# A change to a kernel

A Trainium2 kernel in raw Bass. Each change is traced through the code before it is run; then its result is given, and at the end why.

## The inputs

From the reference program:

~~~python
kernel_name = 'mk_seq_postln_d1_jaxref_r4_234f24'
~~~

The reference program's inputs, by name, type and shape:

~~~text
L0_attn_x: float32 [8, 512, 256]
L0_attn_Wq: float32 [256, 256]
L0_attn_Wk: float32 [256, 256]
L0_attn_Wv: float32 [256, 512]
L0_attn_Wg: float32 [256, 512]
L0_attn_Wo: float32 [512, 256]
L0_attn_gn_weight: float32 [128]
L0_ffn_w_gate: int32 [768, 256]
L0_ffn_w_up: int32 [768, 256]
L0_ffn_w_down: int32 [256, 768]
~~~

## The kernel

This version passes the check below. Parts that the changes do not touch are left out, as marked.

~~~python
from contextlib import ExitStack
import numpy as np
import concourse.bass as bass
from concourse import mybir
F32 = mybir.dt.float32
F32R = mybir.dt.float32r
I32 = mybir.dt.int32
ALU = mybir.AluOpType
ACT = mybir.ActivationFunctionType
P = 128
D = 256
KD = D // P
H = 4
DK = 64
DV = 128
V = H * DV
HID = 768
HB = HID // P
SEQ = 512
TS = SEQ // P
# ... lines 21 to 26 left out
NATURAL = 2 * TS
def rope_tables():
# ... lines 29 to 36 left out
    full = full.reshape(TS, P, 2, 2 * H, DK // 2).transpose(1, 0, 2, 3, 4)
# ... lines 38 to 46 left out
def build_block(nc, xT, x, w_proj, w_o, gn, w_ffn, rope, rope_by_row, out):
    tokens = x.shape[0]
    NT = tokens // P
    NSEQ = NT // TS
    LAST = NT + DOWN_LAG + 2
    FIRST_LOOP = 3
    with ExitStack() as ctx:
# ... lines 54 to 68 left out
        state = sb("state", [P, 2, DV])
# ... lines 70 to 73 left out
        rope_sb = sb("rope_sb", [P, TS, 2, 2 * H, DK // 2])
# ... lines 75 to 92 left out
        qkT = sb("qkT", [P, 4, P])
# ... lines 94 to 139 left out
        b_state = bank("b_state")
# ... lines 141 to 144 left out
        rope_in = [sem(f"rope_in{t}") for t in range(TS)]
# ... lines 146 to 162 left out
        o_done, state_done = sem("o_done"), sem("state_done")
        state_half, state_kept = sem("state_half"), sem("state_kept")
        squared, ms_ready, rms_ready, y_ready = sem("squared"), sem("ms_ready"), sem("rms_ready"), sem("y_ready")
        yT_done, yT_high, yT_split = sem("yT_done"), sem("yT_high"), sem("yT_split")
        wo_done, z1_ready, z1_stats, z1_moments = sem("wo_done"), sem("z1_ready"), sem("z1_stats"), sem("z1_moments")
        z1_var, z1_rstd, x1_ready = sem("z1_var"), sem("z1_rstd"), sem("x1_ready")
        x1T_done, x1T_high, x1T_split = sem("x1T_done"), sem("x1T_high"), sem("x1T_split")
        x1_kept = sem("x1_kept")
        ffn_done = [sem(f"ffn_done{j}") for j in range(3)]
        silu_done = [sem(f"silu_done{j}") for j in range(3)]
        h_ready = [sem(f"h_ready{j}") for j in range(3)]
        h_high = [sem(f"h_high{j}") for j in range(3)]
        h_split = [sem(f"h_split{j}") for j in range(3)]
        down_done, z2_ready, z2_stats, z2_moments = sem("down_done"), sem("z2_ready"), sem("z2_stats"), sem("z2_moments")
        z2_var, z2_rstd, x2_ready = sem("z2_var"), sem("z2_rstd"), sem("x2_ready")
        stored = [sem(f"stored{r}") for r in range(2)]
        def half(h):
            return slice((h % 2) * DK, (h % 2 + 1) * DK)
        def head_bank(n, a):
            return b_ffn[a] if is_slot(n, 1) else b_head[a]
        def update_bank(s, t, j):
            return b_state[:, 0:2 * DV] if j == 0 else x1_bank(s, t)[:, 256:256 + 2 * DV]
        def scores_of(n, h):
            return head_bank(n, h % 2)[:, (h // 2) * P:(h // 2 + 1) * P]
        def o_of(n, h):
            return head_bank(n, h % 2)[:, 256 + (h // 2) * DV:256 + (h // 2 + 1) * DV]
        def exists(n, lo=0):
            return not isinstance(n, int) or lo <= n < NT
        def is_slot(s, n):
            return isinstance(s, int) and s == n
        def ffn_slot(s):
# ... lines 194 to 199 stand in the diff
            return isinstance(s, int) and s <= DOWN_LAG
        def natural(s):
            return isinstance(s, int) and s < NATURAL
        def q_block(t):
            return ((t + 1) // 2 % 2, 0) if t % 2 else (t // 2, 1)
        def gate_first(s, t):
            return not natural(s) and t != 1
        def has_q(s, t):
            return t % 2 == 0 or exists(s + 1)
        def qk_bank(s, t):
            return row_bank(t, 0 if natural(s) else 2)
        def v_bank(s, t):
            if not natural(s):
                return row_bank(t, 0)
            return b_ffn[1] if is_slot(s, 0) else row_bank(t, 1 if without_down(s) else 2)
        def g_bank(s, t):
            return b_ffn[0] if is_slot(s, 0) else row_bank(t, 3)
        def wo_bank(s, t):
            return b_rows[1] if is_slot(s, NT) else b_rows[0] if is_slot(s, NT + 1) else row_bank(t, 4)
        def down_bank(s, t):
            if isinstance(s, int) and s >= NT - 1:
                return b_rows[(1, 0, 1, 0, 1, 0, 1)[s - NT + 1]]
            return row_bank(t + 1, 1)
        def x1_bank(s, t):
            return b_state if isinstance(s, int) and s >= NT else b_ffn[(3 * t) % 2]
        def walk_and_drain(eng, slot, drain):
            for s in range(FIRST_LOOP * TS):
                slot(s, s // TS, s % TS, s + 2 < NT)
            with eng.Fori(FIRST_LOOP, NSEQ - 1) as q:
                for t in range(TS):
                    slot(TS * q + t, q, t, True)
            for s in range(NT - TS, NT):
                slot(s, s // TS, s % TS, s + 2 < NT)
            drain()
        def back(q, t, lag):
            d = t - lag
            return q + d // TS, d % TS
        block = ctx.enter_context(nc.Block())
        @block.sync
        def _(sp):
# ... lines 240 to 269 left out
            def slot(s, q, t):
                ring = t // 2
                pair = 2 * q + t // 2 + 2
                if natural(s) and t % 2 == 1 and not is_slot(s, 1):
                    sp.wait_ge(xT_split, s + 1)
                    load_xT(pair, ring)
                if not natural(s) and t % 2 == 0 and (not isinstance(s, int) or 2 * pair < NT):
# ... lines 277 to 279 left out
                if t % 2 == 0 and exists(m) and (not isinstance(s, int) or m + 4 < NT):
# ... lines 281 to 288 left out
            def drain():
                for s in range(NT, LAST):
                    slot(s, s // TS, s % TS)
# ... lines 292 to 295 left out
        def _(pe):
# ... lines 297 to 308 left out
            def split_product(dst, stat, mov, begun=False, more=False, last_waits=None):
                n = len(stat)
                for i in range(n):
# ... lines 312 to 314 left out
                    for j, (a, b) in enumerate(passes):
                        if last_waits and i == n - 1 and j == len(passes) - 1:
                            last_waits()
                        mm = pe.matmul(dst, a, b, start=(i == 0 and j == 0 and not begun),
                                       stop=(i == n - 1 and j == len(passes) - 1 and not more),
                                   skip_group_check=begun or more)
                return mm
            def projection_passes(dst, stat, mov, whole):
# ... lines 323 to 325 left out
                for i in range(whole):
                    a, b = passes[i]
                    pe.matmul(dst[:], a, b, start=i == 0, stop=False, skip_group_check=True)
                for c, cols in enumerate((slice(0, 256), slice(256, 512))):
                    for i in range(whole, n):
                        a, b = passes[i]
                        mm = pe.matmul(dst[:, cols], a, b[:, cols], start=c == 0 and i == 0, stop=i == n - 1,
                                       skip_group_check=True)
                return mm
            def turn_qk(s, q, t):
                if exists(s):
                    pe.wait_ge(rotated, s + 1)
                    wait_bank(s, 1, turn_stages)
                    for b in range(0 if natural(s) else 2, 4):
                        mm = pe.transpose(b_turn[:, b * P:(b + 1) * P], qk[:, t % 2, b * P:(b + 1) * P], ident[:])
                    mm.then_inc(qkT_done, 1)
            def project(s, q, t, c, done):
# ... lines 343 to 347 left out
                if c == (0 if natural(s) else 1):
                    pe.wait_ge(xT_split, s + 1)
                if is_slot(s, 0):
                    pass
                elif without_down(s):
# ... lines 353 to 356 left out
                    elif c == 1:
# ... lines 358 to 360 left out
                elif natural(s):
# ... lines 362 to 365 left out
                if is_slot(s, 0):
                    for k in range(KD):
                        pe.wait_ge(wp_high, KD * c + k + 1)
                        pe.matmul(dst[:], stat[k][0], mov[k][0], start=k == 0, stop=False, skip_group_check=True)
                        pe.matmul(dst[:], stat[k][1], mov[k][0], start=False, stop=False, skip_group_check=True)
                        pe.wait_ge(wp_split, KD * c + k + 1)
                        mm = pe.matmul(dst[:], stat[k][0], mov[k][1], start=False, stop=k == KD - 1,
                                       skip_group_check=True)
                elif is_slot(s, 1) or c == 2 and natural(s) and s <= FFN_LAG:
                    mm = split_product(dst[:], stat, mov)
                else:
                    mm = projection_passes(dst, stat, mov, (2, 0, 3)[c] if natural(s) else (None, 2, 3)[c])
                mm.then_inc(done, 1)
# ... lines 379 to 383 left out
            def keys_and_queries(s, q, t, last_waits=None):
# ... lines 385 to 390 left out
                stat = [(xT_hi[:, ring, k, at:at + P], xT_lo[:, ring, k, at:at + P]) for k in range(KD)]
                mov = [(wp_hi[:, 0, k, 256:512], wp_lo[:, 0, k, 256:512]) for k in range(KD)]
                only_k = not has_q(s, t)
                mm = split_product(dst[:, 256:512], stat, mov, last_waits=last_waits if only_k else None)
                if has_q(s, t):
                    mm = query_block(dst, *q_block(t), None if is_slot(s, NATURAL) else last_waits)
                mm.then_inc(qk_done, 1)
                if is_slot(s, NATURAL):
                    pe.wait_ge(qkT_kept, s)
                    query_block(b_turn, 0, 0, last_waits).then_inc(q_first_done, 1)
            def free_heads(s, q, t):
                n, (qn, tn) = s - 1, back(q, t, 1)
                if not exists(n):
                    return
                pe.wait_ge(qkT_kept, n + 1)
                if is_slot(n, 2):
                    pe.wait_ge(y_ready, 1)
                elif exists(n - 1) and not is_slot(n, 1):
                    pe.wait_ge(masked, n)
                    pe.wait_ge(y_ready, n)
                if not natural(n):
                    pe.wait_ge(q_rotated, s - 8 if tn % 2 else s - 7)
                if tn > 0:
                    pe.wait_ge(state_kept, states_to(qn, tn - 1))
                elif exists(n - 2):
# ... lines 416 to 423 stand in the diff
                        return qkT[half(h), h // 2]
                    return qT[half(h), tn // 2, h // 2, (tn % 2) * P:(tn % 2 + 1) * P]
                n, (qn, tn) = s - 1, back(q, t, 1)
                if exists(n):
                    if natural(s):
# ... lines 429 to 450 stand in the diff
                if exists(n):
                    pe.wait_ge(x1_ready, n + 1)
                    if isinstance(s, int) and s >= NT:
                        pe.wait_ge(state_kept, 3 * NSEQ)
                        pe.wait_ge(x1T_split, n)
                    elif ffn_slot(s - 1):
                        pe.wait_ge(h_ready[1], s - FFN_LAG)
                    else:
                        pe.wait_ge(y_ready, 2)
                    dst = x1_bank(s, t)
                    for k in range(KD):
                        mm = pe.transpose(dst[:, k * P:(k + 1) * P], x1[:, tn, k * P:(k + 1) * P], ident[:])
                    mm.then_inc(x1T_done, 1)
            def retain(s, q, t):
                n, (qn, tn) = s - 1, back(q, t, 1)
                if not exists(n):
                    return
                pe.wait_ge(masked, n + 1)
                pe.wait_ge(v_copied, n + 1)
                for h in range(H):
                    mm = pe.matmul(o_of(n, h), attn[:, h, :], v_sb[:, tn % 2, h * DV:(h + 1) * DV],
                                   start=False, stop=True, skip_group_check=True)
                mm.then_inc(o_done, 1)
# ... lines 474 to 485 stand in the diff
                                for h in (2 * pr, 2 * pr + 1):
                                    mm = pe.matmul(update_bank(s, t, j)[half(h), pr * DV:(pr + 1) * DV],
                                                   qk[half(j), tn % 2, 256 + h * DK:256 + (h + 1) * DK],
                                                   v_sb[half(j), tn % 2, h * DV:(h + 1) * DV],
                                                   start=pr == 0, stop=True, skip_group_check=True)
                    mm.then_inc(state_done, 1)
            def turn_y(s, q, t):
                n = s - 2
                if exists(n):
                    pe.wait_ge(y_ready, n + 1)
                    wait_bank(s, 0, turn_stages)
                    if is_slot(s, NATURAL):
                        pe.wait_ge(q_first_copied, 1)
                    for h in range(H):
                        mm = pe.transpose(b_turn[:, h * P:(h + 1) * P], y[:, h * P:(h + 1) * P], ident[:])
                    mm.then_inc(yT_done, 1)
            def gate_up_block(s, q, t, j, wide, last_waits=None):
                if not ffn_slot(s):
                    return
                f, ring = s - FFN_LAG, ((t - FFN_LAG) // 2) % 2
# ... lines 506 to 513 stand in the diff
                    pe.wait_ge(h_ready[j + 1], f)
                mov = [(x1T_hi[:, ring, k, :], x1T_lo[:, ring, k, :]) for k in range(KD)]
                for kind in range(2):
                    stat = [(gate_up(wf_hi, k, kind, hb), gate_up(wf_lo, k, kind, hb) if wide else None)
                            for k in range(KD)]
                    mm = split_product(dst[:, kind * 256:(kind + 1) * 256], stat, mov,
                                       last_waits=last_waits if kind == 1 else None)
                mm.then_inc(ffn_done[j], 1)
            def attention_out(s, q, t):
                n = s - 2
                if exists(n):
                    pe.wait_ge(yT_split, n + 1)
                    if is_slot(s, 2):
                        pe.wait_ge(wo_split, 1)
                    if without_down(s):
                        pe.wait_ge(rot_parts, s + 1)
                    elif is_slot(s, NT) or is_slot(s, NT + 1):
                        pe.wait_ge(z2_ready, s - DOWN_LAG)
                    else:
                        wait_bank(s, 4, first_row_stages if natural(s) else row_stages)
                    stat = [(yT_hi[:, h * P:(h + 1) * P], yT_lo[:, h * P:(h + 1) * P]) for h in range(H)]
                    mov = [(wo_hi[:, h, :], wo_lo[:, h, :]) for h in range(H)]
                    split_product(wo_bank(s, t)[:, 0:D], stat, mov).then_inc(wo_done, 1)
            def down(s, q, t, wide, parts=(0, 1, 2), free=None):
                n = s - DOWN_LAG
                if not exists(n):
# ... lines 540 to 546 left out
                for j in parts:
# ... lines 548 to 550 left out
                    mm = split_product(down_bank(s, t)[:, 0:D], stat, mov, j > 0, j < 2)
                if 2 in parts:
                    mm.then_inc(down_done, 1)
# ... lines 554 to 557 left out
            def warm(n):
                for _ in range(n):
                    pe.matmul(b_state[:], ones[:], attn[:].rearrange("p a b -> p (a b)"), start=True, stop=True)
            def first_projection(s, q, t):
                if natural(s):
# ... lines 563 to 565 left out
                if is_slot(s, 1):
                    turn_qk(0, 0, 0)
            def to_projections(s, q, t, wide):
# ... lines 569 to 571 left out
                if natural(s) and not is_slot(s, FFN_LAG + 1):
                    project(s, q, t, 1, v_done)
                elif not natural(s) and not gate_first(s, t):
                    keys_and_queries(s, q, t)
                if is_slot(s, 0):
# ... lines 577 to 581 left out
                else:
                    gate_up_block(s - 1, q1, t1, 2, wide, None if natural(s) else heads_free)
# ... lines 584 to 588 left out
            def to_outputs(s, q, t):
                if isinstance(s, int) and s <= FFN_LAG:
# ... lines 591 to 595 left out
                if not is_slot(s, 0):
                    turn_qk(s, q, t)
            def slot(s, q, t, wide):
                if is_slot(s, FFN_LAG + 1):
# ... lines 600 to 642 left out
            def rest(wide):
                for s in range(FFN_LAG + 1, FIRST_LOOP * TS):
                    slot(s, s // TS, s % TS, wide)
                with pe.Fori(FIRST_LOOP, NSEQ - 1) as q:
                    for t in range(TS):
                        slot(TS * q + t, q, t, wide)
                for s in range(NT - TS, NT):
                    slot(s, s // TS, s % TS, wide)
# ... lines 651 to 654 left out
            for s in range(FFN_LAG + 1):
                first_projection(s, s // TS, s % TS)
                to_projections(s, s // TS, s % TS, False)
                to_outputs(s, s // TS, s % TS)
            s = FFN_LAG + 1
            first_projection(s, s // TS, s % TS)
            sum_wide()
            project(s, s // TS, s % TS, 1, v_done)
# ... lines 663 to 669 left out
        def _(act):
            def split_xT(s, q, t):
# ... lines 672 to 675 left out
                act.copy(xT_hi[:, ring, :, at:at + P], xT_raw[:, ring, :, at:at + P]).then_inc(xT_high, 1)
            def keep_qk(s, q, t):
                n = s - 1
                if exists(n):
# ... lines 680 to 682 left out
                    first = 0 if natural(n) else 2
                    act.copy(qkT[:, first:4], b_turn[:, first * P:512].rearrange("p (b n) -> p b n", n=P)).then_inc(
                        qkT_kept, 1)
            def turn_quarters(dst, src, a):
                low, high = slice(a * DK, a * DK + DK // 2), slice(a * DK + DK // 2, (a + 1) * DK)
                act.copy(dst[low], src[high, 0:256])
                return act.copy(dst[high], src[low, 0:256])
            def turn_q(s, q, t, a):
                if exists(s) and has_q(s, t):
                    if a == 0:
                        act.wait_ge(q_cosines, s - NATURAL + 1)
                        if not is_slot(s, NATURAL):
# ... lines 695 to 698 left out
            def copy_first_q():
                act.wait_ge(q_first_done, 1)
                act.copy(q_first[:], b_turn[:, 0:256]).then_inc(q_first_copied, 1)
# ... lines 702 to 705 left out
            def keep_x1(s, q, t):
                n, tn = s - 4, back(q, t, 4)[1]
                if exists(n):
                    act.wait_ge(x1_ready, n + 1)
                    if is_slot(s, FFN_LAG):
# ... lines 711 to 713 left out
                    act.copy(x1_late[:, tn, :], x1[:, tn, :]).then_inc(x1_kept, 1)
            def copy_v(s, q, t):
                if exists(s):
                    act.wait_ge(v_done, s + 1)
                    if exists(s - 2):
                        act.wait_ge(o_done, s - 1)
                        act.wait_ge(state_done, states_to(*back(q, t, 2)))
                    act.copy(v_sb[:, t % 2], v_bank(s, t)[:]).then_inc(v_copied, 1)
            def split_x1T(s, q, t):
                n = s - X1T_LAG
                if exists(n):
                    ring, at = ((t - 3) // 2) % 2, ((t - 3) % 2) * P
                    act.wait_ge(x1T_done, n + 1)
                    if exists(n - 4):
                        act.wait_ge(ffn_done[2], n - 2 if (t - 3) % 2 == 0 else n - 3)
                    act.copy(x1T_hi[:, ring, :, at:at + P],
                             x1_bank(s, t)[:, 0:KD * P].rearrange("p (k n) -> p k n", k=KD)).then_inc(x1T_high, 1)
            def gate_v(s, q, t):
                if exists(s):
                    act.wait_ge(g_done, s + 1)
                    if exists(s - 2):
                        act.wait_ge(y_ready, s - 1)
                    act.activation(g_sb[:, t % 2], g_bank(s, t)[:], ACT.Silu).then_inc(g_gated, 1)
            def split_y(s, q, t):
                n = s - 2
                if exists(n):
                    act.wait_ge(yT_done, n + 1)
                    if exists(n - 1):
                        act.wait_ge(wo_done, n)
                    act.copy(yT_hi[:], b_turn[:]).then_inc(yT_high, 1)
            def mean_squares(s, q, t):
                n, tn = s - 1, back(q, t, 1)[1]
                if exists(n):
                    act.wait_ge(o_done, n + 1)
                    if exists(n - 2):
                        act.wait_ge(ms_ready, n - 1)
                    for h in range(H):
                        if h > 0 or exists(n - 1):
# ... lines 752 to 762 stand in the diff
                u, f = (3 * t + j) % 2, s - FFN_LAG
                act.wait_ge(ffn_done[j], f + 1)
                if j == 2:
                    act.wait_ge(h_ready[0], f + 1)
                elif exists(f - 1):
                    act.wait_ge(h_ready[j + 1], f)
                act.activation(act_g[:, u], b_ffn[u][:, 0:256], ACT.Silu, scale=SCALE).then_inc(silu_done[j], 1)
            def split_h(s, t, j):
                if not ffn_slot(s):
                    return
                hb, u, f = 3 * (t % 2) + j, (3 * t + j) % 2, s - FFN_LAG
                act.wait_ge(h_ready[j], f + 1)
                if exists(f - 4):
                    act.wait_ge(down_done, f - 2 if t % 2 == 0 else f - 3)
                act.copy(h_hi[:, ((t - FFN_LAG) // 2) % 2, hb], h_full[:, u]).then_inc(h_high[j], 1)
            def split_ffn(c):
                act.wait_ge(wf_in[c], 16)
                act.copy(wf_hi[:, ffn_kept(c)], wf_int[:, ffn_part(c)]).then_inc(wf_high, 1)
            def sum_low_ffn(c):
                act.wait_ge(wf_split, c + 1)
                act.activation(wf_int[:, ffn_part(c)].bitcast(F32), wf_lo[:, ffn_kept(c)].bitcast(F32), ACT.Square,
                               accum_out=wide_rows[:, c:c + 1]).then_inc(low_squared, 1)
            act.wait_ge(filled, 1)
            act.activation(silu_first[:], half_neg[:, 0:1], ACT.Silu)
            split_xT(0, 0, 0)
            split_xT(1, 0, 1)
            for c in range(3):
                for k in range(KD):
                    act.wait_ge(wp_in[KD * c + k], 16)
                    act.copy(wp_hi[:, c, k], wp_raw[:, c, k]).then_inc(wp_high, 1)
            def steady_slot(s, q, t):
                prev = (s - 1, *back(q, t, 1))
# ... lines 795 to 801 stand in the diff
                keep_x1(s, q, t)
                if is_slot(s, NATURAL):
                    split_xT(s + 2, *back(q, t, -2))
                if gate_first(s, t):
                    gate(s - 1, t - 1, 2)
                if exists(s + 3):
                    split_xT(s + 3, *back(q, t, -3))
                if not gate_first(s, t):
                    gate(s - 1, t - 1, 2)
                if is_slot(s, NATURAL):
                    copy_first_q()
                turn_q(s, q, t, 0)
                split_x1T(s, q, t)
                split_y(s, q, t)
                turn_q(s, q, t, 1)
                split_h(s - 1, t - 1, 2)
                gate_v(s, q, t)
                gate(s, t, 0)
                if is_slot(s, NATURAL):
                    turn_first_q()
            def early_slot(s, q, t):
                prev = (s - 1, *back(q, t, 1))
                if s == 0:
                    copy_v(s, q, t)
                    gate_v(s, q, t)
# ... lines 827 to 833 stand in the diff
                copy_v(s, q, t)
                if s == 1 or s == 2:
                    split_ffn(s - 1)
                if s == 4:
                    sum_low_ffn(3)
                split_x1T(s, q, t)
                split_y(s, q, t)
                if s == 2 or s == 3:
                    split_ffn(2 * s - 2)
                gate_v(s, q, t)
                if s == 4:
                    sum_low_ffn(4)
                mean_squares(s, q, t)
                if s == 2 or s == 3:
                    split_ffn(2 * s - 1)
                if s == 2 or s == 3:
                    sum_low_ffn(s - 2)
                if s == 4:
                    sum_low_ffn(5)
                    keep_x1(s, q, t)
            def first_ffn_slot(s, q, t):
                keep_qk(s, q, t)
                copy_v(s, q, t)
                gate(s - 1, t - 1, 0)
                split_xT(s + 2, *back(q, t, -2))
                gate(s - 1, t - 1, 1)
                split_h(s - 1, t - 1, 0)
                keep_x1(s, q, t)
                gate(s - 1, t - 1, 2)
                split_h(s - 1, t - 1, 1)
                split_x1T(s, q, t)
                split_y(s, q, t)
                split_h(s - 1, t - 1, 2)
                gate_v(s, q, t)
                gate(s, t, 0)
            def slot(s, q, t, ahead):
                prev = (s - 1, *back(q, t, 1))
                if not natural(s):
                    steady_slot(s, q, t)
                    return
                if s <= FFN_LAG:
                    early_slot(s, q, t)
                    return
                if s == FFN_LAG + 1:
                    first_ffn_slot(s, q, t)
# ... lines 879 to 885 stand in the diff
                split_h(s - 1, t - 1, 1)
                split_xT(s + 2, *back(q, t, -2))
                copy_v(s, q, t)
                gate(s - 1, t - 1, 2)
                split_x1T(s, q, t)
                split_y(s, q, t)
                split_h(s - 1, t - 1, 2)
                gate_v(s, q, t)
                gate(s, t, 0)
            def drain():
# ... lines 896 to 902 stand in the diff
                split_h(NT - 1, -1, 1)
                gate(NT - 1, -1, 2)
                split_x1T(*at(0))
                split_y(*at(0))
                split_h(NT - 1, -1, 2)
                keep_x1(*at(1))
                mean_squares(*at(0))
                gate(NT, 0, 0)
                split_h(NT, 0, 0)
                gate(NT, 0, 1)
                gate(NT, 0, 2)
                split_h(NT, 0, 1)
                split_y(*at(1))
                split_h(NT, 0, 2)
                gate(NT + 1, 1, 0)
                split_h(NT + 1, 1, 0)
                gate(NT + 1, 1, 1)
                split_x1T(*at(1))
                split_h(NT + 1, 1, 1)
                keep_x1(*at(2))
                gate(NT + 1, 1, 2)
                split_h(NT + 1, 1, 2)
                split_x1T(*at(2))
                keep_x1(*at(3))
                for t in (2, 3):
# ... lines 928 to 932 left out
        def _(dve):
# ... lines 934 to 960 left out
            def rotate_cos(s, q, t):
                if exists(s):
                    dve.wait_ge(qk_done, s + 1)
                    if isinstance(s, int) and s < TS:
# ... lines 965 to 975 left out
            def rotate(s, q, t):
                if exists(s):
# ... lines 978 to 980 left out
                    if exists(s - 2):
                        dve.wait_ge(qkT_done, s - 1)
                        dve.wait_ge(state_done, states_to(*back(q, t, 2)))
# ... lines 984 to 987 left out
            def rotate_k(s, q, t):
                if exists(s):
                    dve.wait_ge(qk_done, s + 1)
                    dve.wait_ge(rotated, s)
                    if not is_slot(s, NATURAL):
# ... lines 993 to 999 left out
            def rotate_q(s, q, t):
                if exists(s) and has_q(s, t):
                    pair, block = q_block(t)
                    if is_slot(s, NATURAL) or is_slot(s, NATURAL + 1):
# ... lines 1004 to 1007 left out
            def sum_k(s, q, t):
                if exists(s):
                    if has_q(s, t):
                        dve.wait_ge(k_parts, s - NATURAL + 1)
# ... lines 1012 to 1014 left out
                    dve.wait_ge(state_done, states_to(*back(q, t, 2)))
# ... lines 1016 to 1020 left out
            def finish_q(s, q, t):
                if not natural(s) and has_q(s, t):
# ... lines 1023 to 1026 left out
                    dve.wait_ge(q_parts, 1 if is_slot(s, NATURAL) else s - 6)
                    if not (isinstance(s, int) and s < NATURAL + 3):
# ... lines 1029 to 1038 left out
            def hidden(s, t, j):
                if not ffn_slot(s):
# ... lines 1041 to 1043 left out
                if j == 0 and ffn_slot(s) and not (isinstance(s, int) and s >= NT):
# ... lines 1045 to 1047 left out
                elif exists(f - 1):
# ... lines 1049 to 1059 left out
            def norm_2(s, q, t):
                n, (qn, tn) = s - DOWN_LAG - 1, back(q, t, DOWN_LAG + 1)
                r = tn % 2
                if exists(n):
                    dve.wait_ge(z2_rstd, n + 1)
                    if exists(n - 2):
                        dve.wait_ge(stored[r], 16 * (2 * qn + tn // 2))
                    dve.tensor_scalar(x2[:, r, :], z2[:, r, :], mv2[:, r, 0:1], rs2[:, r, 0:1], ALU.subtract,
                                      ALU.mult).then_inc(x2_ready, 1)
            def mask(s, q, t):
                n = s - 1
                if exists(n):
                    dve.wait_ge(scores_done, n + 1)
                    if is_slot(s, 1):
                        dve.wait_ge(consts, 1)
                    if exists(n - 1):
                        dve.wait_ge(o_done, n)
                    by_half = attn[:].rearrange("p (c a) n -> p a c n", a=2)
                    for a in range(2):
                        last = dve.tensor_tensor(by_half[:, a], head_bank(n, a)[:, 0:256].rearrange("p (c n) -> p c n", c=2),
                                                 causal[:].unsqueeze(1).broadcast_to((P, 2, P)), ALU.mult)
                    last.then_inc(masked, 1)
            def split_x1T(s, q, t):
                n = s - X1T_LAG
                if exists(n):
                    ring, at = ((t - 3) // 2) % 2, ((t - 3) % 2) * P
                    dve.wait_ge(x1T_high, n + 1)
                    dve.tensor_tensor(x1T_lo[:, ring, :, at:at + P],
                                      x1_bank(s, t)[:, 0:KD * P].rearrange("p (k n) -> p k n", k=KD),
                                      x1T_hi[:, ring, :, at:at + P].bitcast(F32), ALU.subtract).then_inc(x1T_split, 1)
            def split_y(s, q, t):
                n = s - 2
                if exists(n):
                    dve.wait_ge(yT_high, n + 1)
# ... lines 1094 to 1100 stand in the diff
                        dve.tensor_copy(flat, update_bank(s, t, 1)).then_inc(state_half, 1)
                    else:
# ... lines 1103 to 1111 stand in the diff
                if exists(n):
                    dve.wait_ge(rms_ready, n + 1)
                    dve.wait_ge(g_gated, n + 1)
                    if exists(n - 1):
                        dve.wait_ge(yT_done, n)
                    for h in range(H):
                        cols = slice(h * DV, (h + 1) * DV)
                        last = dve.scalar_tensor_tensor(y[:, cols], o_of(n, h), rms[:, tn % 2, h:h + 1],
                                                        g_sb[:, tn % 2, cols], ALU.mult, ALU.mult)
                    last.then_inc(y_ready, 1)
            def residual_1(s, q, t):
                n, (qn, tn) = s - 2, back(q, t, 2)
                if exists(n):
                    dve.wait_ge(wo_done, n + 1)
                    dve.wait_ge(x_in[tn // 2], 16 * (qn + 1))
                    if exists(n - 1):
                        dve.wait_ge(x1_ready, n)
                    dve.tensor_tensor(z1[:], wo_bank(s, t)[:, 0:D], x_sb[:, tn, :], ALU.add).then_inc(z1_ready, 1)
                    dve.wait_ge(z1_ready, n + 1)
                    dve.bn_stats(st1[:], z1[:]).then_inc(z1_stats, 1)
            def moments_1(n, waited=False):
                if exists(n):
                    if not waited:
                        dve.wait_ge(z1_stats, n + 1)
                    dve.bn_aggr(mv1[:], st1[:]).then_inc(z1_moments, 1)
            def residual_2(s, q, t):
# ... lines 1138 to 1153 left out
            def steady_slot(s, q, t):
                prev = (s - 1, *back(q, t, 1))
                norm_2(*prev)
                if is_slot(s, NATURAL + 1):
                    finish_first_q()
                norm_1(s, q, t)
                if not is_slot(s, NATURAL + 1):
                    finish_q(*prev)
                gated_output(*prev)
                hidden(s - 1, t - 1, 1)
                residual_2(*prev)
                stats_2(*prev)
# ... lines 1166 to 1169 left out
                moments_2(s - DOWN_LAG - 1, back(q, t, DOWN_LAG + 1)[1], waited=has_q(s, t))
                if not gate_first(s, t):
                    hidden(s - 1, t - 1, 2)
                mask(s, q, t)
                split_x1T(s, q, t)
                add_lower(s, q, t)
                split_y(s, q, t)
                sum_k(s, q, t)
                add_upper(s, q, t)
                if is_slot(s, NATURAL):
                    finish_q(s, q, t)
                residual_1(s, q, t)
                hidden(s, t, 0)
                moments_1(s - 2, waited=True)
            def early_slot(s, q, t):
                prev = (s - 1, *back(q, t, 1))
                if s < 3:
                    norm_1(s, q, t)
                    rotate_cos(s, q, t)
                    rotate_sin(s, q, t)
                    gated_output(*prev)
                else:
                    gated_output(*prev)
                    norm_1(s, q, t)
                    rotate_cos(s, q, t)
                    rotate_sin(s, q, t)
# ... lines 1196 to 1207 stand in the diff
                    split_ffn(2 * s - 2)
                if s == 4:
                    split_ffn(5)
                residual_1(s, q, t)
                moments_1(s - 2)
            def first_ffn_slot(s, q, t):
                prev = (s - 1, *back(q, t, 1))
                tell_wide()
                gated_output(*prev)
                norm_1(s, q, t)
                rotate_cos(s, q, t)
                hidden(s - 1, t - 1, 0)
                rotate_sin(s, q, t)
                hidden(s - 1, t - 1, 1)
# ... lines 1222 to 1229 stand in the diff
            def slot(s, q, t):
                prev = (s - 1, *back(q, t, 1))
                if not natural(s):
                    steady_slot(s, q, t)
                    return
                if s <= FFN_LAG:
                    early_slot(s, q, t)
                    return
                if s == FFN_LAG + 1:
                    first_ffn_slot(s, q, t)
                    return
                norm_2(*prev)
                norm_1(s, q, t)
                rotate_cos(s, q, t)
                rotate_sin(s, q, t)
                gated_output(*prev)
                hidden(s - 1, t - 1, 1)
                residual_2(*prev)
                stats_2(*prev)
                rotate(s, q, t)
                moments_2(s - DOWN_LAG - 1, back(q, t, DOWN_LAG + 1)[1], waited=True)
# ... lines 1251 to 1257 stand in the diff
            def drain():
                at = lambda t: (NT + t, NSEQ, t)
                def sum_2(t):
                    residual_2(*at(t))
                    stats_2(*at(t))
                    moments_2(NT + t - DOWN_LAG, back(NSEQ, t, DOWN_LAG)[1])
                norm_2(*at(-1))
                norm_1(*at(0))
                gated_output(*at(-1))
                hidden(NT - 1, -1, 1)
                sum_2(-1)
                hidden(NT - 1, -1, 2)
                mask(*at(0))
                split_x1T(*at(0))
                split_y(*at(0))
                norm_2(*at(0))
                hidden(NT, 0, 0)
                residual_1(*at(0))
                gated_output(*at(0))
                hidden(NT, 0, 1)
                hidden(NT, 0, 2)
                residual_2(*at(0))
                split_y(*at(1))
                moments_1(NT - 2)
                stats_2(*at(0))
# ... lines 1283 to 1288 left out
                split_x1T(*at(1))
# ... lines 1290 to 1293 left out
                split_x1T(*at(2))
# ... lines 1295 to 1310 left out
        def _(pool):
# ... lines 1312 to 1327 left out
            def split_h(s, t, j):
                if not ffn_slot(s):
# ... lines 1330 to 1335 left out
            def rms_norm(s, q, t):
                n, tn = s - 1, back(q, t, 1)[1]
                if exists(n):
                    pool.wait_ge(squared, 4 * n + 4)
                    if exists(n - 2):
                        pool.wait_ge(y_ready, n - 1)
# ... lines 1342 to 1362 left out
            def steady_slot(s, q, t):
                prev = (s - 1, *back(q, t, 1))
                inv_std_1(*prev)
                rms_norm(*prev)
                split_h(s - 1, t - 1, 0)
                split_h(s - 1, t - 1, 1)
                if is_slot(s, NATURAL):
# ... lines 1370 to 1374 left out
            def slot(s, q, t, ahead):
                if not natural(s):
# ... lines 1377 to 1389 left out
                if is_slot(s, 0):
# ... lines 1391 to 1448 left out
~~~

## The check

Each version is built for the chip and then run in the instruction-level simulator with its race detector on. The run must end, and the outputs must be finite and agree with the reference within bounds. A version can fail by a data race, a semaphore race, a deadlock, NaN or inf, wrong values, a read of memory that it has not written, or a refusal by the build. The simulator fills memory that was never written with NaN and refuses most reads of bytes that still belong to an earlier tile. The race detector takes semaphore waits and drains, with what follows from them, as order. Queue order serves between TensorE's matmuls and transposes, except in the row-tile case below; on another engine it does not order a compute instruction's write after an earlier compute instruction's read, whatever the distance. It also counts as data races, when nothing orders them, two engines on one PSUM bank and 32-partition quadrant, reads included; two matmuls from different row tiles of one tiling mode into one bank and quadrant; and two Pool instructions in which different Q7 cores both read or both write the same 16 partitions, the cores being counted from each operand's start partition. A wait on an engine's compute instruction covers its earlier compute instructions. Most reads of SBUF or PSUM bytes last written under another tensor's name are refused, padding included.

## Change 1, to the kernel above

~~~diff
--- before.py
+++ after.py
@@ -194,6 +194,8 @@
             return not isinstance(s, int) or FFN_LAG <= s < NT + FFN_LAG
         def states_to(q, t):
             return 3 * q + min(t + 1, TS - 1)
+        def halves_to(n, q, t):
+            return states_to(q, t) - (0 if is_slot(n, 0) else 1)
         def row_bank(t, k):
             return b_rows[(5 * t + k) % 2]
         def without_down(s):
@@ -416,8 +418,10 @@
                     pe.wait_ge(state_kept, states_to(qn, tn) - 1)
                 if tn < TS - 1:
                     pe.wait_ge(v_copied, n + 1)
-                    if not natural(n):
+                    if ffn_slot(s - 1):
                         pe.wait_ge(h_ready[1], s - FFN_LAG)
+                    elif is_slot(s, 3):
+                        pe.wait_ge(y_ready, 2)
             def recall_and_score(s, q, t):
                 def q_of(n, tn, h):
                     if natural(n):
@@ -429,22 +433,14 @@
                         free_heads(s, q, t)
                     if tn > 0:
                         for h in range(H):
-                            if natural(s):
-                                pe.matmul(o_of(n, h), q_of(n, tn, h), state[half(h), h // 2],
+                            for i in range(2):
+                                pe.matmul(o_of(n, h)[half(i)], q_of(n, tn, h)[:, half(i)], state[half(h), h // 2],
                                           start=h < 2, stop=False, skip_group_check=True)
-                            else:
-                                for i in range(2):
-                                    pe.matmul(o_of(n, h)[half(i)], q_of(n, tn, h)[:, half(i)], state[half(h), h // 2],
-                                              start=h < 2, stop=False, skip_group_check=True)
                     for h in range(H):
-                        if natural(s):
-                            mm = pe.matmul(scores_of(n, h), qkT[half(h), 2 + h // 2], q_of(n, tn, h),
-                                           start=(tn == 0 and h < 2), stop=True, skip_group_check=True)
-                        else:
-                            for j in range(2):
-                                mm = pe.matmul(scores_of(n, h)[half(j)], qkT[half(h), 2 + h // 2, half(j)],
-                                               q_of(n, tn, h), start=(tn == 0 and h < 2), stop=True,
-                                               skip_group_check=True)
+                        for j in range(2):
+                            mm = pe.matmul(scores_of(n, h)[half(j)], qkT[half(h), 2 + h // 2, half(j)],
+                                           q_of(n, tn, h), start=(tn == 0 and h < 2), stop=True,
+                                           skip_group_check=True)
                     mm.then_inc(scores_done, 1)
             def turn_x1(s, q, t):
                 n, tn = s - X1T_LAG, back(q, t, X1T_LAG)[1]
@@ -474,12 +470,12 @@
             def update_state(s, q, t):
                 n, tn = s - 1, back(q, t, 1)[1]
                 if exists(n) and tn < TS - 1:
-                    if natural(n):
+                    if is_slot(n, 1):
                         for h in range(H):
                             mm = pe.matmul(b_state[half(h), (h // 2) * DV:(h // 2 + 1) * DV],
                                            qk[:, tn % 2, 256 + h * DK:256 + (h + 1) * DK],
                                            v_sb[:, tn % 2, h * DV:(h + 1) * DV],
-                                           start=(tn == 0 and h < 2), stop=tn == TS - 2, skip_group_check=True)
+                                           start=h < 2, stop=True, skip_group_check=True)
                     else:
                         for pr in range(2):
                             for j in range(2):
@@ -506,8 +502,8 @@
                 hb, dst = 3 * (t % 2) + j, b_ffn[(3 * t + j) % 2]
                 if j == 0:
                     pe.wait_ge(x1T_split, s - 3 if isinstance(s, int) and s >= NT and t % 2 else s - 2)
-                if j == 0 and not natural(s) and not (isinstance(s, int) and (s == NATURAL or s >= NT)) and t > 0:
-                    pe.wait_ge(state_half, states_to(q, t - 1) - 6)
+                if j == 0 and not (isinstance(s, int) and s >= NT) and t > 0:
+                    pe.wait_ge(state_half, halves_to(s - 1, q, t - 1))
                 if j == 2:
                     pe.wait_ge(h_ready[0], f + 1)
                 elif exists(f - 1):
@@ -752,11 +748,6 @@
                             act.wait_ge(squared, 4 * n + h)
                         act.activation(sq[:], o_of(n, h), ACT.Square, scale=float(DV) ** -0.5,
                                        accum_out=ms[:, tn % 2, h:h + 1]).then_inc(squared, 1)
-            def keep_state(s, q, t):
-                qn, tn = back(q, t, 1)
-                if exists(s - 1) and natural(s - 1) and tn < TS - 1:
-                    act.wait_ge(state_done, states_to(qn, tn))
-                    act.copy(state[:], b_state[:, 0:2 * DV].rearrange("p (c n) -> p c n", c=2)).then_inc(state_kept, 1)
             def gate(s, t, j):
                 if not ffn_slot(s):
                     return
@@ -795,7 +786,6 @@
                 mean_squares(*prev)
                 keep_qk(s, q, t)
                 copy_v(s, q, t)
-                keep_state(*prev)
                 gate(s - 1, t - 1, 1)
                 split_h(s - 1, t - 1, 0)
                 split_h(s - 1, t - 1, 1)
@@ -827,7 +817,6 @@
                     split_xT(s + 2, *back(q, t, -2))
                     return
                 keep_qk(s, q, t)
-                keep_state(*prev)
                 if s == 4:
                     sum_low_ffn(2)
                 split_xT(s + 2, *back(q, t, -2))
@@ -879,7 +868,6 @@
                     return
                 mean_squares(*prev)
                 keep_qk(s, q, t)
-                keep_state(*prev)
                 gate(s - 1, t - 1, 1)
                 split_h(s - 1, t - 1, 0)
                 keep_x1(s, q, t)
@@ -896,7 +884,6 @@
                 at = lambda t: (NT + t, NSEQ, t)
                 mean_squares(*at(-1))
                 keep_qk(*at(0))
-                keep_state(*at(-1))
                 gate(NT - 1, -1, 1)
                 split_h(NT - 1, -1, 0)
                 keep_x1(*at(0))
@@ -1094,7 +1081,7 @@
                     dve.tensor_tensor(yT_lo[:], b_turn[:], yT_hi[:].bitcast(F32), ALU.subtract).then_inc(yT_split, 1)
             def add_lower(s, q, t):
                 n, (qn, tn) = s - 1, back(q, t, 1)
-                if exists(n) and not natural(n) and tn < TS - 1:
+                if exists(n) and not is_slot(n, 1) and tn < TS - 1:
                     flat = state[:].rearrange("p c n -> p (c n)")
                     dve.wait_ge(state_done, states_to(qn, tn))
                     if tn == 0:
@@ -1103,9 +1090,12 @@
                         dve.tensor_tensor(flat, update_bank(s, t, 1), flat, ALU.add).then_inc(state_half, 1)
             def add_upper(s, q, t):
                 n, (qn, tn) = s - 1, back(q, t, 1)
-                if exists(n) and not natural(n) and tn < TS - 1:
+                if exists(n) and tn < TS - 1:
                     flat = state[:].rearrange("p c n -> p (c n)")
-                    dve.wait_ge(state_half, states_to(qn, tn) - 6)
+                    if is_slot(n, 1):
+                        dve.wait_ge(state_done, states_to(qn, tn))
+                    else:
+                        dve.wait_ge(state_half, halves_to(n, qn, tn))
                     dve.tensor_tensor(flat, update_bank(s, t, 0), flat, ALU.add).then_inc(state_kept, 1)
             def gated_output(s, q, t):
                 n, tn = s - 1, back(q, t, 1)[1]
@@ -1196,12 +1186,16 @@
                 if s < 3:
                     rotate(s, q, t)
                 mask(s, q, t)
+                split_x1T(s, q, t)
+                add_lower(s, q, t)
+                if s < 3:
+                    add_upper(s, q, t)
                 if s == 1:
                     split_wo()
                     split_ffn(0)
-                split_x1T(s, q, t)
                 split_y(s, q, t)
                 if s >= 3:
+                    add_upper(s, q, t)
                     rotate(s, q, t)
                 if s == 2 or s == 3:
                     split_ffn(2 * s - 3)
@@ -1222,8 +1216,10 @@
                 mask(s, q, t)
                 hidden(s - 1, t - 1, 2)
                 split_x1T(s, q, t)
+                add_lower(s, q, t)
                 split_y(s, q, t)
                 rotate(s, q, t)
+                add_upper(s, q, t)
                 residual_1(s, q, t)
                 hidden(s, t, 0)
                 moments_1(s - 2, waited=True)
@@ -1251,7 +1247,9 @@
                 hidden(s - 1, t - 1, 2)
                 mask(s, q, t)
                 split_x1T(s, q, t)
+                add_lower(s, q, t)
                 split_y(s, q, t)
+                add_upper(s, q, t)
                 residual_1(s, q, t)
                 hidden(s, t, 0)
                 moments_1(s - 2, waited=True)
~~~

### Trace

1. Diff by hunk.
 - `halves_to` counts `state_half`; n=1 is skipped.
 - `free_heads`: the `h_ready[1]` wait now applies when `ffn_slot(s - 1)`; slot 3 waits `y_ready` 2.
 - `recall_and_score`: natural slots now use 64-row halves.
 - `update_state`: only n=1 keeps the single K=128 product; the rest use `b_state` plus `x1_bank` columns 256:512.
 - `gate_up_block`: j=0 waits `state_half` for every t>0 below NT.
 - ACT `keep_state` goes, with its four calls.
 - `add_lower`/`add_upper` now cover natural chunks, in three DVE slot bodies; `split_x1T` moves up in `early_slot`.

2. Semaphore counts. `state_half` rises for n=0, 2, 4, 5, 6, 8, and so on: 1, 2, 3, 4, 5, 6. `halves_to(0,0,0)` = 1-0 = 1; n=2 gives 3-1 = 2; n=4 gives (3+1)-1 = 3; n=6 gives 6-1 = 5; n=8 gives 7-1 = 6. All agree. In the loop `is_slot` is False, so the form is `states_to - 1`. The old `- 6` counted from n=8 as 1; five earlier increments explain the change. `state_kept` rises once per updating chunk: 1, 2, 3 in sequence 0, and `3 * NSEQ` at the end, as `turn_x1` expects.

3. Removed waits. `keep_state` waited `state_done` and then wrote `state`. `add_lower` waits `state_done` at `states_to(qn, tn)`; `add_upper` for n=1 does the same; the other `add_upper` calls wait `state_half`, which follows it. ACT then touches neither `state` nor `b_state` for this work. In the drain, `keep_state(*at(-1))` was already a no-op, since its chunk is not natural.

4. Is `state` safe between consecutive DVE instructions? The Trainium skill says VectorE's pipeline flush does not make a same-engine read-after-write safe, so a semaphore path is needed. For n=1, `add_upper` reads what `add_upper` of n=0 wrote. It waits `state_done` 2; PE reaches that product only after `pe.wait_ge(state_kept, states_to(qn, tn - 1))`, which is `state_kept` 1. The path holds. For n=2, `add_lower` reads the result of n=1; PE waited `state_kept` 2 first. `add_upper` after `add_lower` has `state_half`. For n=4 (tn=0) a `tensor_copy` overwrites `state`; PE's recall for n=3 is earlier on the queue than the update that raises `state_done`.

5. First trip, n=0 at s=1, t=1. The second bank is `x1_bank` = `b_ffn[3 % 2]` = `b_ffn[1]`, columns 256:512. That bank held `v_bank(0)`. Is V copied? `pe.wait_ge(v_copied, n + 1)` is 1, so yes. The row halves j=0 and j=1 go to different banks, so row tiles do not share one. `start=pr == 0` clears each 64-partition half once; pr=1 uses other columns and overwrites clear bits. At s=2 the heads of n=1 take `b_ffn[0]` and `b_ffn[1]`; `state_kept` 1 comes after `add_lower` and `add_upper` of n=0, so the bank is free.

6. n=1 at s=2. `x1_bank` would be `b_ffn[0]`, which the heads occupy; hence the single product to `b_state`. `start=h < 2` clears partitions 0-63 and 64-127, and h=2, 3 write other columns. `update_bank(s, t, 0)` is `b_state[:, 0:256]`, the same bytes. The old read by `add_upper` of n=0 is ordered by `state_kept` 1.

7. n=2 at s=3, t=3: bank `b_ffn[1]`, last used by the heads of n=1. The new `pe.wait_ge(y_ready, 2)` covers its mask, squares and gating. Could it deadlock? `y_ready` 2 comes from `gated_output(*prev)`, first in DVE's slot 3. It needs `rms_ready` 2, from `mean_squares` of n=1 at ACT's slot 2, `g_gated` 2, and `yT_done` 1 from PE's slot 2. None of the printed inputs needs slot 3's recall. `turn_x1` at s=3 already demands the same value.

8. n=4 at s=5, t=1: bank `b_ffn[1]`. Slot 4's block j=1 used `b_ffn[(0+1) % 2]` = `b_ffn[1]`; `h_ready[1]` at 5-4 = 1 is exactly that block (`s - FFN_LAG`, taking FFN_LAG as 4, as `x1T_split` at s-2 and the s == 4 branches suggest). `hidden(s - 1, t - 1, 1)` stands before `mask` in DVE, so it does not need this slot's scores. At s=6, `b_ffn[0]` was used by slot 5's j=1 ((3+1)%2=0): the wait is 2, correct.

9. After the read: j=0 of slot s uses `b_ffn[(3*t) % 2]`, the same bank as the lower half. The wait is `halves_to(s - 1, q, t - 1)`: s=5 gives 3, s=7 gives 5. At s=4 t=0, so there is no such wait, and j=1 goes to `b_ffn[1]`, which `add_lower` of n=2 read. j=0 waits `x1T_split` 2, raised by DVE's slot 4 after slot 3's `add_lower`; a wait covers earlier instructions, so it is ordered. `free_heads` of n=3 also waits `state_kept` 3.

10. Does transposing x1 collide with the lower half in that bank? `split_x1T` precedes `add_lower` in every body, which is why it moved up. It waits `x1T_high`, so ACT's read and PE's transposes are over before `add_lower` reads. ACT's read against PE's update products needs `update_state` before `turn_x1` on PE. That call order for natural slots is in left-out lines (584-588). `free_heads` taking the bank's wait ahead of the scores fits update first, but does not show it.

11. DVE order against PE. At s=3: `mask`, `split_x1T`, `add_lower`, `split_y`, `add_upper`, `rotate`. `add_lower` needs slot 3's `update_state`; PE's `attention_out` needs `yT_split`, and `turn_qk(3)`, last in `to_outputs`, needs `rotate`. A cycle would arise only if `update_state` followed `attention_out`; those lines are left out too. At s=1, 2, `rotate` comes before the adds, and `split_wo`, `split_ffn` after them; the `update_state` there needs `v_copied`, already available.

12. `recall_and_score` halves. `q_of` natural is `qkT[half(h), h // 2]`, [64,128], so `[:, half(i)]` is legal. Row tile h%2 goes to `head_bank(n, h % 2)`, so row tiles keep separate banks. h=0 and h=1 start both 64-partition halves of their banks; h=2, 3 use other columns. For tn>0 the scores have start False on cleared bits and overwrite; `retain` adds to the recall. With tn=0 the scores' start clears the o columns and `retain` overwrites. Values are unchanged.

13. Operands: `add_upper` takes one PSUM and one SBUF input, legal on VectorE; no new buffer is made.

14. Weighing: counts, bank hand-overs and same-engine paths close. The riskiest new access is the natural lower half in `b_ffn`; the `h_ready[1]`/`y_ready` waits before it and `halves_to` after it close its ends. What remains is PE's left-out order of `update_state` against `turn_x1` and `attention_out`; a race there would be the likeliest failure. The printed lines point to a pass.

Verdict before the run: it passes the check (chance of passing: 74 in 100).

### Result

The version passed the check. It also gave the right result on a Trainium2 chip.

## Why change 1 passed

A near version failed with a data race:

~~~text
PsumBankConflict: PSUM bank conflict (core 0): DVE READ(b_ffn1) and the earlier PE WRITE(b_ffn1) both use PSUM bank 7, partitions 0-31, and nothing orders them: the earlier instruction is PE instruction #187 and engine DVE is only synchronized with PE instructions through #185.
Prior Instruction I-481 :  PE Matmult out=[dt.float32@b_ffn1_set+128:[[512, 128], [1, 128]]] in=[dt.float32@ident_set:[[128, 128], [1, 128]], dt.float32@x1_set+128:[[1024, 128], [1, 128]]] start_tensor_calc=True stop_tensor_calc=True is_transpose=True tile_size=(128, 128) tile_position=(0, 0)  update:S[x1T_done]++1
[cut]
~~~

From that version to this one:

~~~diff
--- before.py
+++ after.py
@@ -1187,12 +1187,14 @@
                     rotate(s, q, t)
                 mask(s, q, t)
+                split_x1T(s, q, t)
                 add_lower(s, q, t)
-                add_upper(s, q, t)
+                if s < 3:
+                    add_upper(s, q, t)
                 if s == 1:
                     split_wo()
                     split_ffn(0)
-                split_x1T(s, q, t)
                 split_y(s, q, t)
                 if s >= 3:
+                    add_upper(s, q, t)
                     rotate(s, q, t)
                 if s == 2 or s == 3:
~~~

The riskiest access is `add_lower` in DVE's `early_slot` at s=3. There n=2, and `update_bank(s, t, 1)` lies in `b_ffn[(3 * t) % 2]` = `b_ffn[1]`, the bank into which `turn_x1` transposes x1 of n=0 in the same slot. `add_lower` waits only `state_done`, raised by the state products, which says nothing of later transposes.

The moved `split_x1T(s, q, t)` closes it. It waits `x1T_high`, which ACT raises after waiting `x1T_done`, so `add_lower`, next on DVE, starts knowing that PE's transposes and ACT's read are over.

The near version had `add_lower` ahead of `split_x1T`. Its message names a DVE read of `b_ffn1` and PE #187, a transpose from `x1_set+128` that raises `x1T_done`, with DVE synchronized only through #185. The read is likely slot 3's `add_lower`, and #185 likely the product that raises `state_done`. The later place of `add_upper` at s=3 was not run alone; `add_upper` reads `b_state`, not the bank named.

The deciding rule is the check's: two engines on one bank and quadrant need an order, reads included. The Trainium skill describes the same collision as a hardware error.

The trace in hindsight. The forecast was right. Step 10 decided it: "`split_x1T` precedes `add_lower` in every body, which is why it moved up", and the near version's message confirms that reason. 

Step 10's doubt about `update_state` before `turn_x1` rested on left-out lines; the message, with #185 known to DVE and the transpose at #187, makes that order likely for slot 3, and the pass shows no race elsewhere. Step 11 also rested on left-out lines for `attention_out`; the pass rules out the deadlock. Step 8 guessed FFN_LAG as 4, which no printed line states.

To carry over. When a change puts a second product in another columns range of a PSUM bank that PE also fills in the same slot, check that the reading engine has waited for every PE write to that bank issued before its read can run, not only for the product it reads; here the order of two calls on DVE supplied that wait.
